# A change to a kernel

A Trainium2 kernel in raw Bass. Each change is traced through the code before it is run; then its result is given, and at the end why.

## The inputs

From the reference program:

~~~python
kernel_name = 'mk_decoder_preln_d1_seqx_r4_0e44dd'
~~~

The reference program's inputs, by name, type and shape:

~~~text
x: float32 [4, 512, 256]
ctx_768: float32 [4, 512, 192]
L0_attn_Wq: float32 [256, 256]
L0_attn_Wk: float32 [256, 256]
L0_attn_Wv: float32 [256, 256]
L0_attn_Wo: float32 [256, 256]
L0_attn_bo: float32 [256]
L0_xattn_Wq: float32 [256, 256]
L0_xattn_bq: float32 [256]
L0_xattn_Wkv: float32 [192, 512]
L0_xattn_bkv: float32 [512]
L0_xattn_Wo: float32 [256, 256]
L0_xattn_bo: float32 [256]
L0_ffn_gate_weight: float32 [8, 256]
L0_ffn_ln_gamma: float32 [256]
L0_ffn_ln_beta: float32 [256]
L0_ffn_wi: float32 [8, 256, 1024]
L0_ffn_wo: float32 [8, 1024, 256]
L0_ffn_conf_w1: float32 [128, 256]
L0_ffn_conf_b1: float32 [128]
L0_ffn_conf_w2: float32 [1, 128]
L0_ffn_conf_b2: float32 [1]
L0_ffn_comp_w: float32 [1, 256]
L0_ffn_comp_b: float32 [1]
~~~

## The kernel

This version passes the check below. Parts that the changes do not touch are left out, as marked.

~~~python
from contextlib import ExitStack
import concourse.bass as bass
from concourse import mybir
P = 128
F32 = mybir.dt.float32
BF16 = mybir.dt.bfloat16
I32 = mybir.dt.int32
ALU = mybir.AluOpType
ACT = mybir.ActivationFunctionType
AX_X = mybir.AxisListType.X
B, S, D = 4, 512, 256
DC = 192
H, HD = 16, 16
E, I, CAP = 8, 1024, 512
N_TOK = B * S
T = S // P
C = D // P
CK = DC // 2
G, GH = 4, 4
IC = I // P
EPS = 1e-5
SCALE = HD ** -0.5
SLOTS = E * CAP
Q_PARTS = (0, 0, 0, 1, 1, 2)
K_PARTS = (0, 1, 2, 0, 1, 0)
SROWS = HD * len(Q_PARTS)
NPB = 3
XROWS = SROWS + 2
C_PRE, C_MQ, C_MK, C_ID, C_REV, C_JUNK, C_COS, C_SIN = 0, 128, 256, 384, 512, 520, 524, 588
C_ALL = C_SIN + T * HD
SEGMENTS = [(a, 2 * pair + p) for pair in range(B // 2) for a in range(2) for p in range(2)]
JOBS = [(a, b, g) for a, b in SEGMENTS for g in range(G)]
SLOTS_OF_JOB = T * GH
AT_MAX, AT_MAX_MOVE = 20, 21
AT_EXP, AT_PV = 27, 31
AT_OT = AT_PV + SLOTS_OF_JOB + 2
AT_NORM = AT_OT + 1
N_SLOTS = SLOTS_OF_JOB * (len(JOBS) - 1) + AT_NORM + 1
N_S, N_E = 2, 3
PARTS_OF = {"lnx": 6, "lny": 6, "fin": 8, "xT": 2, "qk": 4, "v": 2, "rT": 5, "kc": 3, "vc": 2, "oT": 2, "o": 2, "yT": 2,
            "qc": 3, "tT": 2, "logit": 1, "rank": 1}
AHEAD = [(f, n) for f in (("lnx", 0), ("xT", 0), ("qk", 0), ("rT", 0), ("v", 0)) for n in range(PARTS_OF[f[0]])]
FILL = {}
def add_fills():
    def put(step, slot, f, every=1):
        for n in range(PARTS_OF[f[0]]):
            FILL.setdefault(min(step * SLOTS_OF_JOB + slot + n * every, N_SLOTS - 1), []).append((f, n))
# ... lines 48 to 76 left out
SPLIT_KINDS = ("rT", "kc", "qc")
NO_BANK = ("lnx", "lny", "fin")
S_USES = ([(h, tiles) for h in range(GH) for tiles in ((3,), (0, 2), (1,))],
          [(h, (q,)) for h in range(GH) for q in range(T)])
def at_slot(slot, stage):
    j, n = divmod(slot - stage, SLOTS_OF_JOB)
    return (JOBS[j], n) if 0 <= j < len(JOBS) else (None, n)
def job_at(slot, stage):
    j, n = at_slot(slot, stage)
    return j if n == 0 else None
def scores_at(slot):
    j, n = at_slot(slot, 0)
    return [(j, k) for k in range(n * len(S_USES[j[0]]) // SLOTS_OF_JOB, (n + 1) * len(S_USES[j[0]]) // SLOTS_OF_JOB)] if j else []
def values_at(slot):
    j, n = at_slot(slot, AT_PV)
    rate = SLOTS_OF_JOB / (SLOTS_OF_JOB - 2)
    return [(j, k) for k in range(int((n - 2) * rate), int((n - 1) * rate))] if j and n >= 2 else []
def walk():
    for f, n in AHEAD:
        yield ("fill", f, n)
    for slot in range(N_SLOTS):
        yield ("slot", slot)
        for f, n in FILL.get(slot, ()):
            yield ("fill", f, n)
class Counts:
    def __init__(self):
        self.ring, self.score, self.exp, self.split, self.norm, self.bias = {}, {}, {}, {}, {}, {}
# ... lines 104 to 127 left out
def build(nc, x, ctxT, consts, wqkv, wo, xwq, xwkv, xwo, bq, bk, rows5, gateT, wi, wo_e, out):
    cnt = Counts()
    spill = nc.dram_tensor("spill", [NPB, 3, P, S], BF16, kind="Internal")
    disp = nc.dram_tensor("disp", [SLOTS + N_TOK, D], F32, kind="Internal")
    ydram = nc.dram_tensor("ydram", [SLOTS, D], F32, kind="Internal")
    resid = nc.dram_tensor("resid", [B, S, D], F32, kind="Internal")
    with ExitStack() as stack:
        def sb(name, shape, dt=F32):
            return stack.enter_context(nc.sbuf_tensor(name, shape, dt))
        def sem(name):
            return stack.enter_context(nc.semaphore(name))
        def two(name):
            return [sem(name + "0"), sem(name + "1")]
        cst = sb("cst", [P, C_ALL - 3 * P])
        cosT = cst[:, C_COS - C_ID:C_COS - C_ID + T * HD].rearrange("p (t d) -> p t d", t=T)
        sinT = cst[:, C_SIN - C_ID:C_SIN - C_ID + T * HD].rearrange("p (t d) -> p t d", t=T)
        identf = cst[:, 0:P]
        cstb = sb("cstb", [P, 4 * P], BF16)
# ... lines 146 to 151 left out
        bq_sb = sb("bq_sb", [P, C])
        bk_sb = sb("bk_sb", [P, C])
        rows_sb = sb("rows_sb", [P, 5, D])
        bo_sb = [rows_sb[:, 0, :], rows_sb[:, 1, :]]
        bv_sb, gam_sb, bet_sb = (rows_sb[:, n, :] for n in (2, 3, 4))
        gate_sb = sb("gate_sb", [P, C, E])
        xb = [sb(f"xb{n}", [P, T, D]) for n in range(3)]
        xn = [sb("xn0", [P, T, D]), sb("xn1", [P, T, D])]
        tok = sb("tok", [P, T, D])
        xnT = sb("xnT", [P, C, S])
        ctx_sb = sb("ctx_sb", [CK, 2, S])
        rs = sb("rs", [P, 2, 2 * D])
        rot = sb("rot", [P, T, 2 * D])
        att = sb("att", [P, T, D])
        attT = sb("attT", [P, C, S])
        pv_sb = sb("pv_sb", [P, S])
        cst4 = pv_sb
        rem32 = sb("rem32", [P, 2, S])
        parts = sb("parts", [P, NPB, 3, S], BF16)
        V = [sb("v0", [P, T, H, 2 * HD]), sb("v1", [P, T, H, 2 * HD])]
        rsum = sb("rsum", [P, 2, T, GH])
        mx = sb("mx", [P, 2, GH, T])
        nmx = sb("nmx", [P, 2, 2, GH * T], BF16)
        mrow = sb("mrow", [2 * GH * T, 2, P], BF16)
        stats = sb("stats", [P, T, 6])
        mv = sb("mv", [P, T, 2])
# ... lines 178 to 188 left out
        count = sb("count", [P, E])
        small = sb("small", [P, 12, T])
        junk = sb("junk", [P, T])
        sidx = sb("sidx", [P, T], I32)
        gidx = sb("gidx", [P, B, T], I32)
        wtok = sb("wtok", [P, B, T])
        slab = sb("slab", [P, 8192 + 4 * 4096])
        prob = slab[:, 0:8192].rearrange("p (t h s) -> p t h s", t=T, h=GH)
        o = 8192
        def stack_view():
            nonlocal o
            o += 4096
            return slab[:, o - 4096:o].bitcast(BF16).rearrange("p (h s) -> p h s", h=H)
        qst = [stack_view(), stack_view()]
        kst = [stack_view(), stack_view()]
        o = 0
        def carve(n):
            nonlocal o
            o += n
            return slab[:, o - n:o]
        woe_sb = carve(2 * IC * D).rearrange("p (b c d) -> p b c d", b=2, c=IC)
        wi_sb = carve(2 * C * I).rearrange("p (b c d) -> p b c d", b=2, c=C)
        hT = carve(IC * CAP).rearrange("p (c s) -> p c s", c=IC)
        dsp = carve(2 * T * D).rearrange("p (b t d) -> p b t d", b=2, t=T)
        dspT = carve(2 * C * CAP).rearrange("p (b c s) -> p b c s", b=2, c=C)
        yb = carve(2 * T * D).rearrange("p (b t d) -> p b t d", b=2, t=T)
        yg = hT.rearrange("p c s -> p (c s)").rearrange("p (n d) -> p n d", n=16)
        rg = slab[:, o - 16 * D:o].rearrange("p (n d) -> p n d", n=16)
        ps = stack.enter_context(nc.psum_tensor("ps", [P, 8, S], F32))
        s_bank = [ps[:, n, :] for n in range(N_S)]
        e_bank = [ps[:, N_S + n, :] for n in range(N_E)]
        pv_bank = ps[:, 5, :]
        r_bank = [ps[:, n, :] for n in (6, 7)]
        d_cst, d_w, d_ctx, d_out, d_zero = (sem(n) for n in ("d_cst", "d_w", "d_ctx", "d_out", "d_zero"))
        d_wqkv = sem("d_wqkv")
        d_x = [sem(f"d_x{n}") for n in range(3)]
        c_ready, v_ready, z_ready = sem("c_ready"), sem("v_ready"), sem("z_ready")
        ring_full = two("ring_full")
        ring_moved = two("ring_moved")
        xn_ready = sem("xn_ready")
        bias_ready = sem("bias_ready")
        rot_ready = sem("rot_ready")
        hi_ready, mid_ready = sem("hi_ready"), sem("mid_ready")
        rem_ready, lo_ready = sem("rem_ready"), sem("lo_ready")
        d_spill = [sem(f"d_spill{n}") for n in range(NPB)]
        d_q = [[sem(f"d_q{p}{c}") for c in range(C)] for p in range(2)]
        d_k = [[sem(f"d_k{p}{c}") for c in range(C)] for p in range(2)]
        s_full, s_free = sem("s_full"), sem("s_free")
        mx_ready = sem("mx_ready")
        d_max = [[sem(f"d_max{p}{g}") for g in range(G)] for p in range(2)]
        e_full, e_done = sem("e_full"), sem("e_done")
        pv_full, pv_moved = sem("pv_full"), sem("pv_moved")
        res_ready, d_res = sem("res_ready"), two("d_res")
        tokg_ready, tok_ready = sem("tokg_ready"), sem("tok_ready")
        ez_ready, oh_ready = sem("ez_ready"), sem("oh_ready")
        idx_ready, d_scat = sem("idx_ready"), sem("d_scat")
        chain = sem("chain")
        t_full, t_free, h_full, h_free, y_full, y_free = (sem(n) for n in ("t_full", "t_free", "h_full", "h_free", "y_full", "y_free"))
        d_wi, d_wo, d_dsp, d_y = two("d_wi"), two("d_wo"), two("d_dsp"), two("d_y")
        d_rg, d_yg = sem("d_rg"), [sem(f"d_yg{n}") for n in range(16)]
        o_ready = sem("o_ready")
        block = stack.enter_context(nc.Block())
        def wait(eng, s, value):
            if value > 0:
                eng.wait_ge(s, value)
        def wait_credit(eng, s, value):
            eng.wait_ge(s, value + 1)
        def full(eng, name):
            n = cnt.ring[name]
            eng.wait_ge(ring_full[n % 2], n // 2 + 1)
        def bank(name):
            return r_bank[cnt.ring[name] % 2]
        def filled(ins, name):
            ins.then_inc(ring_full[cnt.ring[name] % 2], 1)
        def moved(eng, *names):
            for n in (0, 1):
                wait(eng, ring_moved[n], max([cnt.ring[name] // 2 + 1 for name in names if cnt.ring[name] % 2 == n], default=0))
        def ring_uses(n):
            return (len(cnt.ring) + 1 - n) // 2
        def moves(ins, name):
            ins.then_inc(ring_moved[cnt.ring[name] % 2], 1)
        def stack_full(a, b):
            return ((b // 2) * 2 + a + 1) * 16 * len(Q_PARTS)
        def max_rows_sent(j):
            a, b, g = j
            return ((b // 2) * 2 + a) * 32 + 32
        @block.sync
        def _(sp):
            def stack_places(f):
                p = f[1] % 2
                if f[0] == "rT":
                    return [(qst[p], d_q[p][0], 0, 0), (kst[p], d_k[p][0], 0, 0), (qst[p], d_q[p][1], 1, 0), (kst[p], d_k[p][1], 1, 0)]
                stk, sems = (kst[p], d_k[p]) if f[0] == "kc" else (qst[p], d_q[p])
                return [(stk, sems[c], c, 1) for c in range(C)]
            def load_w(e, par):
                sp.dma_start(wi_sb[:, par, :, :], wi[e].rearrange("(c p) n -> p c n", p=P)).then_inc(d_wi[par], 16)
                sp.dma_start(woe_sb[:, par, :, :], wo_e[e].rearrange("(c p) n -> p c n", p=P)).then_inc(d_wo[par], 16)
            sent = []
            def stack_part(f, n):
                places = stack_places(f)
                if n < len(places):
                    k = cnt.split[f + (n,)]
                    sp.wait_ge(lo_ready, k + 1)
                    if k >= NPB:
                        sp.wait_ge(*sent[k - NPB])
                    sp.dma_start(spill[k % NPB].rearrange("j p n -> p j n"), parts[:, k % NPB, :, :]).then_inc(d_spill[k % NPB], 16)
                if n > 0:
                    k = cnt.split[f + (n - 1,)]
                    stk, done, c, a = places[n - 1]
                    sp.wait_ge(d_spill[k % NPB], 16 * (k // NPB + 1))
                    for i, j in enumerate(Q_PARTS if stk in qst else K_PARTS):
                        sp.dma_start(stk[16 * i:16 * i + 16, 8 * c:8 * c + 8, :],
                                     spill[k % NPB, j].rearrange("(h d) n -> d h n", h=8)).then_inc(done, 16)
                    sent.append((done, stack_full(a, f[1])))
            def max_job(j):
# ... lines 304 to 306 left out
                for part in range(2):
                    sp.dma_start(qst[b % 2][SROWS + part:SROWS + part + 1, GH * g:GH * g + GH, :].rearrange("p h (t c) -> p (h t) c", c=P),
                                 mrow[16 * part:16 * part + 16, k % 2, :]).then_inc(d_max[b % 2][g], 16)
            def load_rows(b):
                sp.dma_start(xb[b % 3][:, :, :], x[b].rearrange("(t p) d -> p t d", p=P)).then_inc(d_x[b % 3], 16)
            def load_ctx(b):
                sp.dma_start(ctx_sb[:, :, :], ctxT[b].rearrange("(c p) n -> p c n", p=CK)).then_inc(d_ctx, 16)
            def fill(f, n):
                kind, b = f[0:2]
                if kind in SPLIT_KINDS:
                    stack_part(f, n)
                if f == ("oT", B - 1, 1) and n == 0:
                    sp.wait_ge(pv_full, len(JOBS))
                    for par in range(2):
                        load_w(par, par)
                if kind == "vc" and n == 1 and b + 1 < B:
                    full(sp, ("vc", b, 1))
                    load_ctx(b + 1)
                if kind == "rank":
                    sp.wait_ge(res_ready, b + 1)
                    sp.dma_start(resid[b].rearrange("(t p) d -> p t d", p=P), xn[b % 2][:, :, :]).then_inc(d_res[b % 2], 16)
                    if b + 3 < B:
                        load_rows(b + 3)
# ... lines 330 to 341 left out
            load_rows(2)
            sp.wait_ge(z_ready, 1)
            for n in range(E):
                sp.dma_start(disp[n * CAP:(n + 1) * CAP, :].rearrange("(t p) d -> p t d", p=P),
                             tok[:, :, :]).then_inc(d_zero, 16)
            for w in walk():
                if w[0] == "fill":
# ... lines 349 to 351 left out
            def load_slots(e, par):
                sp.dma_start(dsp[:, par, :, :], disp[bass.ds(e * CAP, CAP), :].rearrange("(t p) d -> p t d", p=P)).then_inc(d_dsp[par], 16)
            for n in (0, 1):
                sp.wait_ge(ring_full[n], ring_uses(n))
            sp.wait_ge(d_scat, B * T * 16)
            for par in range(2):
                load_slots(par, par)
            with sp.Fori(0, E // 2) as u:
                for par in range(2):
                    wait_credit(sp, y_free, u * 4 + 2 * par + 2)
                    sp.dma_start(ydram[bass.ds(u * (2 * CAP) + par * CAP, CAP), :].rearrange("(t p) d -> p t d", p=P),
                                 yb[:, par, :, :]).then_inc(d_y[par], 16)
                    load_w((u * 2 + (par + 2)) % E, par)
                    load_slots((u * 2 + (par + 2)) % E, par)
            for par in range(2):
                wait_credit(sp, d_y[par], 8 * E)
            for b in range(B):
                sp.dma_start(rg[:, 4 * b:4 * b + 4, :], resid[b].rearrange("(t p) d -> p t d", p=P)).then_inc(d_rg, 16)
            for b in range(B):
                sp.wait_ge(o_ready, 4 * b + 4)
                sp.dma_start(out[b].rearrange("(t p) d -> p t d", p=P), rg[:, 4 * b:4 * b + 4, :]).then_inc(d_out, 16)
            sp.wait_ge(d_out, 16 * B)
            for par in range(2):
                for d in (d_wi, d_wo, d_dsp):
                    sp.wait_ge(d[par], 8 * E + 16)
        @block.gpsimd
        def _(pool):
            pool.memset(tok[:, :, :], 0.0).then_inc(z_ready, 1)
            pool.memset(onesb[:, :], 1.0).then_inc(c_ready, 1)
            pool.memset(count[:, :], 0.0).then_inc(c_ready, 1)
            for v in V:
                pool.memset(v[:, :, :, HD:2 * HD], 1.0).then_inc(v_ready, 1)
            pool.wait_ge(v_ready, 2)
            pool.memset(kst[0][SROWS:XROWS, :, :], 1.0).then_inc(v_ready, 1)
            pool.wait_ge(v_ready, 3)
            pool.memset(kst[1][SROWS:XROWS, :, :], 1.0).then_inc(v_ready, 1)
            pool.wait_ge(v_ready, 4)
            def add_bias(a, b):
                f = ("lnx", "lny")[a], b
                pool.wait_ge(xn_ready, (cnt.norm[f] + 1) * T)
                pool.wait_ge(d_w, 16 * 8)
                for t in range(T):
                    ins = pool.tensor_tensor(xb[b % 3][:, t, :], xb[b % 3][:, t, :], bo_sb[a], ALU.add)
                ins.then_inc(bias_ready, 1)
            def fill(f, n):
                kind, b = f[0:2]
                if kind == "lnx" and n == 5:
                    add_bias(0, b)
                if kind == "lny" and n == 5:
                    add_bias(1, b)
                if kind == "qk":
                    moved(pool, f + (n,))
                    pool.tensor_tensor(rot[:, n, :], rot[:, n, :], rs[:, n % 2, :], ALU.add).then_inc(rot_ready, 1)
                if kind in SPLIT_KINDS and n > 0:
                    k = cnt.split[f + (n - 1,)]
                    pool.wait_ge(mid_ready, k + 1)
                    pool.tensor_tensor(parts[:, k % NPB, 2, :], rem32[:, k % 2, :], parts[:, k % NPB, 1, :], ALU.subtract).then_inc(lo_ready, 1)
                if kind == "fin" and n == 7:
                    for t in range(T):
                        pool.wait_ge(tokg_ready, b * T + t + 1)
                        pool.tensor_tensor(tok[:, t, :], tok[:, t, :], bet_sb, ALU.add).then_inc(tok_ready, 1)
                    pool.tensor_tensor(xn[b % 2][:, :, :], xn[b % 2][:, :, :], xb[b % 3][:, :, :], ALU.add).then_inc(res_ready, 1)
                if kind == "rank":
                    pool.wait_ge(idx_ready, b + 1)
                    pool.wait_ge(d_zero, 16 * E)
                    for t in range(T):
                        pool.indirect_dma_start(disp[:, :], bass.IndirectOffsetOnAxis(ap=sidx[:, t:t + 1], axis=0),
                                                tok[:, t, :], None).then_inc(d_scat, 16)
            for w in walk():
                if w[0] == "fill":
                    fill(*w[1:])
            for par in range(2):
                wait_credit(pool, d_y[par], 8 * E)
            for n in range(16):
                pool.indirect_dma_start(yg[:, n, :], None, ydram[:, :],
                                        bass.IndirectOffsetOnAxis(ap=gidx[:, n // T, n % T:n % T + 1], axis=0)).then_inc(d_yg[n], 16)
        @block.scalar
        def _(act):
            def move(name, dst, func=ACT.Copy, src=None, **kw):
                full(act, name)
                moves(act.activation(dst, bank(name) if src is None else src, func, **kw), name)
            def exp(j, m):
                kt, h = divmod(m, GH)
                q0 = kt * P if j[0] == 0 else 0
                n = cnt.exp[j, m]
                act.wait_ge(e_full, n + 1)
                act.activation(prob[:, kt, h, q0:S], e_bank[n % N_E][:, q0:S], ACT.Exp, scale=SCALE).then_inc(e_done, 1)
            def split(f, n):
                bias = {"kc": bk_sb, "qc": bq_sb}.get(f[0])
                if bias is not None:
                    act.wait_ge(d_w, 16 * 8)
                if n < PARTS_OF[f[0]] - 1:
                    k = cnt.split[f + (n,)]
                    wait(act, d_spill[k % NPB], 16 * (k // NPB))
                    full(act, f + (n,))
                    if bias is None:
                        ins = act.activation(parts[:, k % NPB, 0, :], bank(f + (n,)), ACT.Copy)
                    else:
                        ins = act.activation(parts[:, k % NPB, 0, :], bank(f + (n,)), ACT.Identity, bias=bias[:, n:n + 1])
                    ins.then_inc(hi_ready, 1)
                if n > 0:
                    k = cnt.split[f + (n - 1,)]
                    moved(act, f + (n - 1,))
                    act.activation(parts[:, k % NPB, 1, :], rem32[:, k % 2, :], ACT.Copy).then_inc(mid_ready, 1)
            def fill(f, n):
                kind, b = f[0:2]
                if kind in ("xT", "yT", "tT"):
                    move(f + (n,), xnT[:, n, :])
                if kind == "oT":
                    move(f + (n,), attT[:, n, :])
                if kind == "v":
                    name = f + (n,)
                    move(name, V[b % 2][:, 2 * n:2 * n + 2, :, 0:HD], src=bank(name).rearrange("p (t h d) -> p t h d", t=2, h=H))
                if kind in SPLIT_KINDS:
                    split(f, n)
                if kind == "logit":
                    moved(act, f + (0,))
                    act.activation(ez[:, :, :], z[:, :, :], ACT.Exp).then_inc(ez_ready, 1)
            for w in walk():
                if w[0] == "fill":
                    fill(*w[1:])
                else:
                    slot = w[1]
                    if job_at(slot, AT_PV + SLOTS_OF_JOB):
                        j = job_at(slot, AT_PV + SLOTS_OF_JOB)
                        act.wait_ge(pv_full, JOBS.index(j) + 1)
                        if JOBS.index(j) > 0:
                            full(act, ("ot", JOBS[JOBS.index(j) - 1]))
                        act.activation(pv_sb[:, :], pv_bank, ACT.Copy).then_inc(pv_moved, 1)
                    j, n = at_slot(slot, AT_EXP)
                    if j:
                        exp(j, n)
            with act.Fori(0, E // 2) as u:
                for par in range(2):
                    for c in range(C):
                        act.wait_ge(t_full, u * 4 + par * 2 + c + 1)
                        act.activation(dspT[:, par, c, :], ps[:, c, :], ACT.Copy).then_inc(t_free, 1)
                    for n in range(IC):
                        act.wait_ge(h_full, u * (2 * IC) + par * IC + n + 1)
                        act.activation(hT[:, n, :], ps[:, 2 + n % 4, :], ACT.Gelu).then_inc(h_free, 1)
        @block.tensor
        def _(pe):
            def take(name, *reads):
                for n in (0, 1):
                    counts = [cnt.ring[r] // 2 + 1 for r in reads if cnt.ring[r] % 2 == n]
                    counts += [cnt.ring[name] // 2] * (cnt.ring[name] % 2 == n)
                    wait(pe, ring_moved[n], max(counts, default=0))
                return bank(name)
            def turn(name, src, ready=None, value=None, reads=()):
                dst = take(name, *reads)
                for t in range(T):
                    if ready is not None:
                        pe.wait_ge(ready, value + t + 1)
                    mm = pe.transpose(dst[:, t * P:(t + 1) * P], src(t), identf)
                filled(mm, name)
            def product(dst, n_chunks, lhsT, rhs):
                for c in range(n_chunks):
                    mm = pe.matmul(dst, lhsT(c), rhs(c), start=(c == 0), stop=(c == n_chunks - 1))
                return mm
            def score(j, n):
                a, b, g = j
                p = b % 2
                hh, tiles = S_USES[a][n]
                h = GH * g + hh
                k = cnt.score[j, n]
                wait(pe, s_free, k - N_S + 1)
                dst, o = s_bank[k % N_S], 0
                for qt in tiles:
                    w = (qt + 1) * P if a == 0 else S
                    mm = pe.matmul(dst[:, o:o + w], qst[p][0:SROWS, h, qt * P:(qt + 1) * P], kst[p][0:SROWS, h, 0:w],
                                   start=True, stop=True)
                    if a == 0:
                        mm = pe.matmul(dst[:, o + w - P:o + w], identb, maskqb, start=False, stop=True, skip_group_check=True)
                    o += w
                mm.then_inc(s_full, 1)
            def score_T(j, m):
                a, b, g = j
                kt, hh = divmod(m, GH)
                h, p = GH * g + hh, b % 2
                n = cnt.exp[j, m]
                if m == 0:
                    pe.wait_ge(d_max[p][g], max_rows_sent(j))
                wait(pe, e_done, n - N_E + 1)
                q0 = kt * P if a == 0 else 0
                dst = e_bank[n % N_E]
                mm = pe.matmul(dst[:, q0:S], kst[p][0:XROWS, h, kt * P:(kt + 1) * P], qst[p][0:XROWS, h, q0:S], start=True, stop=True)
                if a == 0:
                    mm = pe.matmul(dst[:, q0:q0 + P], identb, maskkb, start=False, stop=True, skip_group_check=True)
                mm.then_inc(e_full, 1)
            def values(j, m):
                a, b, g = j
                kt, hh = divmod(m, GH)
                if m == 0:
                    wait(pe, pv_moved, JOBS.index(j))
# ... lines 546 to 548 left out
                q0 = kt * P if a == 0 else 0
                mm = pe.matmul(pv_bank[32 * hh:32 * hh + 32, q0:S], V[b % 2][:, kt, GH * g + hh, :], prob[:, kt, hh, q0:S],
                               start=(kt == 0), stop=True, skip_group_check=True)
                if m == SLOTS_OF_JOB - 1:
                    mm.then_inc(pv_full, 1)
            def turn_max(j):
                name = ("max", j)
# ... lines 556 to 577 left out
            def fill(f, n):
                kind, b = f[0:2]
                p = b % 2
                if kind in ("xT", "yT"):
                    turn(f + (n,), lambda t: xn[p][:, t, n * P:(n + 1) * P], xn_ready, T * cnt.norm["lnx" if kind == "xT" else "lny", b])
                if kind == "tT":
                    turn(f + (n,), lambda t: tok[:, t, n * P:(n + 1) * P], tok_ready, b * T)
                if kind == "oT":
                    turn(f + (n,), lambda t: att[:, t, n * P:(n + 1) * P], reads=(("ot", (f[2], b, G - 1)),))
                if kind == "qk":
                    pe.wait_ge(d_wqkv, 16)
                    dst = take(f + (n,), ("xT", b, 0), ("xT", b, 1))
                    filled(product(dst, C, lambda c: xnT[:, c, n * P:(n + 1) * P], lambda c: wqkv_sb[:, c, 0:2 * D]), f + (n,))
                if kind == "rT" and n < 4:
                    j = (0, 2, 1, 3)[n]
                    turn(f + (n,), lambda t: rot[:, t, j * P:(j + 1) * P], rot_ready, b * T)
                if kind == "kc" and n < C:
                    pe.wait_ge(d_ctx, 16 * b + 16)
                    pe.wait_ge(d_w, 16 * 8)
                    dst = take(f + (n,))
                    filled(product(dst, 2, lambda c: xwkv_sb[:, c, n * P:(n + 1) * P], lambda c: ctx_sb[:, c, :]), f + (n,))
                if kind == "qc" and n < C:
                    dst = take(f + (n,), ("yT", b, 0), ("yT", b, 1))
                    filled(product(dst, C, lambda c: xwq_sb[:, c, n * P:(n + 1) * P], lambda c: xnT[:, c, :]), f + (n,))
                if kind in ("v", "vc", "o"):
                    chunks, lhs, rhs, reads = {
                        "v": (C, xnT, wqkv_sb[:, :, 2 * D:3 * D], ()),
                        "vc": (2, ctx_sb, xwkv_sb[:, :, D:2 * D], ()),
                        "o": (C, attT, wo_sb[f[-1] % 2], (("oT",) + f[1:] + (0,), ("oT",) + f[1:] + (1,))),
                    }[kind]
                    dst = take(f + (n,), *reads)
                    for i in range(2):
                        t = 2 * n + i
                        mm = product(dst[:, i * D:(i + 1) * D], chunks, lambda c: lhs[:, c, t * P:(t + 1) * P], lambda c: rhs[:, c, :])
                    filled(mm, f + (n,))
                if kind == "logit":
                    dst = take(f + (0,), ("tT", b, 0), ("tT", b, 1))
                    for t in range(T):
                        mm = product(dst[:, t * E:(t + 1) * E], C, lambda c: xnT[:, c, t * P:(t + 1) * P], lambda c: gate_sb[:, c, :])
                    filled(mm, f + (0,))
                if kind == "rank":
                    dst = take(f + (0,))
                    pe.wait_ge(oh_ready, b + 1)
                    oh = onehotb[:, :, :].rearrange("p t e -> p (t e)")
                    pe.matmul(dst[:, 0:T * E], prefb, oh, start=True, stop=True, skip_group_check=True)
                    for k in range(1, T):
                        pe.matmul(dst[:, k * E:T * E], onesb[:, :], oh[:, 0:(T - k) * E], start=False, stop=True, skip_group_check=True)
                    for t in range(T):
                        mm = pe.matmul(dst[:, T * E:(T + 1) * E], onesb[:, :], oh[:, t * E:(t + 1) * E], start=False,
                                       stop=True, skip_group_check=True)
                    filled(mm, f + (0,))
            for s in (h_free, y_free):
                pe.sem_inc(s, 1)
            pe.wait_ge(d_cst, 32)
            pe.wait_ge(c_ready, 4)
            pe.wait_ge(v_ready, 4)
            for w in walk():
                if w[0] == "fill":
                    fill(*w[1:])
                else:
                    slot_work(w[1])
            def turn_slots(par, loads, used):
                pe.wait_ge(d_dsp[par], loads)
                for c in range(C):
                    if used is not None:
                        pe.wait_ge(t_free, used + c)
                    for t in range(T):
                        mm = pe.transpose(ps[:, c, :][:, t * P:(t + 1) * P], dsp[:, par, t, c * P:(c + 1) * P], identf)
                    mm.then_inc(t_full, 1)
            pe.wait_ge(s_free, len(cnt.score))
            turn_slots(0, 16, None)
            pe.wait_ge(e_done, len(cnt.exp))
            for n in (0, 1):
                pe.wait_ge(ring_moved[n], ring_uses(n))
            with pe.Fori(0, E // 2) as u:
                for par in range(2):
                    pe.wait_ge(t_free, u * 4 + 2 * par + 2)
                    pe.wait_ge(d_wi[par], u * 16 + 16)
                    for n in range(IC):
                        k = par * IC + n
                        wait_credit(pe, h_free, u * (2 * IC) + max(k - 3, 0))
                        product(ps[:, 2 + n % 4, :], C, lambda c: wi_sb[:, par, c, n * P:(n + 1) * P],
                                lambda c: dspT[:, par, c, :]).then_inc(h_full, 1)
                    turn_slots(1 - par, (u + par) * 16 + 16, u * 4 + 2 * par + 1)
                    pe.wait_ge(d_wo[par], u * 16 + 16)
                    wait_credit(pe, h_free, u * (2 * IC) + (par + 1) * IC)
                    for half in range(2):
                        k = 2 * par + half
                        wait_credit(pe, y_free, u * 4 + max(k - 1, 0))
                        for i in range(2):
                            t = 2 * half + i
                            mm = product(r_bank[half][:, i * D:(i + 1) * D], IC, lambda n: hT[:, n, t * P:(t + 1) * P],
                                         lambda n: woe_sb[:, par, n, :])
                        mm.then_inc(y_full, 1)
        @block.vector
        def _(dve):
            links = [0]
            def link(ins):
                links[0] += 1
                ins.then_inc(chain, 1)
                dve.wait_ge(chain, links[0])
# ... lines 679 to 684 left out
            def rsqrt_end(dst):
                newton_step(dst)
                newton_step(dst)
# ... lines 688 to 692 left out
            def norm_part(f, n, extra=None):
# ... lines 694 to 705 left out
                if n in (4, 5):
                    for t in (2 * n - 8, 2 * n - 7):
                        dve.tensor_scalar(xn[b % 2][:, t, :], xb[b % 3][:, t, :], mv[:, t, 0:1], rstd[:, t:t + 1],
                                          ALU.subtract, ALU.mult).then_inc(xn_ready, 1)
            def rope(f, t):
                name = f + (t,)
# ... lines 712 to 747 left out
            def negate(j):
# ... lines 749 to 752 left out
                dve.scalar_tensor_tensor(out=nmx[:, par, 1, :], in0=m, scalar=-1.0, in1=nmx[:, par, 0, :],
                                         op0=ALU.mult, op1=ALU.subtract).then_inc(mx_ready, 1)
            def max_rows(j):
                k = JOBS.index(j)
                full(dve, ("max", j))
                if k >= 2:
                    a, b, g = JOBS[k - 2]
                    dve.wait_ge(d_max[b % 2][g], max_rows_sent(JOBS[k - 2]))
                moves(dve.tensor_copy(mrow[:, k % 2, :], bank(("max", j)).bitcast(BF16)[0:2 * GH * T, 0:P]), ("max", j))
            def normalise(j):
                a, b, g = j
                k = JOBS.index(j) % 2
                full(dve, ("ot", j))
                src = bank(("ot", j)).rearrange("p (t h d) -> p t h d", t=T, h=GH)
                link(dve.reciprocal(rsum[:, k, :, :], src[:, :, :, HD:HD + 1].rearrange("p t h o -> p t (h o)")))
                for t in range(T):
                    i = dve.tensor_tensor(att[:, t, g * GH * HD:(g + 1) * GH * HD].rearrange("p (h d) -> p h d", h=GH), src[:, t, :, 0:HD],
                                          rsum[:, k, t, :].rearrange("p (h o) -> p h o", o=1).to_broadcast([P, GH, HD]), ALU.mult)
                moves(i, ("ot", j))
# ... lines 772 to 784 left out
            def col(k):
                return small[:, k, :]
            def wide(k):
                return small[:, k, :].rearrange("p (t o) -> p t o", o=1).to_broadcast([P, T, E])
            rev = cst[:, C_REV - C_ID:C_REV - C_ID + E].rearrange("p (o e) -> p o e", o=1).to_broadcast([P, T, E])
            TOP, LAST, DEN, PROB, RANK, KEEP, BASE, KRANK, DIFF, PICK = range(10)
# ... lines 791 to 810 left out
            def fill(f, n):
                kind, b = f[0:2]
                if kind == "lnx" and n == 0:
                    dve.wait_ge(d_x[b % 3], 16 * (b // 3) + 16)
                if kind == "lny" and n == 4:
                    wait(dve, d_res[b % 2], 16 * (b // 2))
                if kind in ("lnx", "lny"):
                    norm_part(f, n)
                if kind == "qk":
                    rope(f, n)
                if kind == "kc":
                    dve.wait_ge(d_w, 16 * 8)
                if kind in SPLIT_KINDS and n < PARTS_OF[kind] - 1:
                    split(f, n)
                if kind == "vc":
                    full(dve, f + (n,))
                    src = bank(f + (n,)).rearrange("p (t h d) -> p t h d", t=2, h=H)
                    for i in range(2):
                        ins = dve.tensor_tensor(V[b % 2][:, 2 * n + i, :, 0:HD], src[:, i, :, :],
                                                bv_sb.rearrange("p (h d) -> p h d", h=H), ALU.add)
                    moves(ins, f + (n,))
                if kind == "o":
                    dve.wait_ge(bias_ready, cnt.bias[("lnx", "lny")[f[2]], b] + 1)
                    full(dve, f + (n,))
                    rows = xb[b % 3][:, 2 * n:2 * n + 2, :]
                    moves(dve.tensor_tensor(rows, bank(f + (n,)).rearrange("p (t d) -> p t d", t=2), rows, ALU.add), f + (n,))
                    moved(dve, f + (n,))
                if kind == "fin" and n < 3:
                    norm_part(f, n)
                if kind == "fin" and n == 3:
                    norm_part(f, n)
                    link(dve.tensor_tensor(rsq[:, :], rstd[:, :], rstd[:, :], ALU.mult))
                    link(dve.tensor_tensor(var2[:, :], rsq[:, :], mv[:, :, 1], ALU.mult))
                if kind == "fin" and n == 4:
                    rsqrt_start(rstd2[:, :], var2[:, :])
                if kind == "fin" and n == 5:
                    rsqrt_end(rstd2[:, :])
                if kind == "fin" and n == 6:
                    norm_part(f, 4)
                    norm_part(f, 5)
                if kind == "fin" and n == 7:
                    dve.wait_ge(d_w, 16 * 8)
                    if b == 0:
                        dve.wait_ge(d_zero, 16 * E)
                    dve.wait_ge(xn_ready, (cnt.norm[f] + 1) * T)
                    wait(dve, d_scat, b * (16 * T))
                    for t in range(T):
                        dve.scalar_tensor_tensor(out=tok[:, t, :], in0=xn[b % 2][:, t, :], scalar=rstd2[:, t:t + 1], in1=gam_sb,
                                                 op0=ALU.mult, op1=ALU.mult).then_inc(tokg_ready, 1)
                if kind == "logit":
                    route_logits(f)
                if kind == "rank":
                    route_ranks(f)
# ... lines 864 to 876 left out
                        if n == len(S_USES[j[0]]) - 1:
                            negate(j)
                    if job_at(slot, AT_MAX_MOVE):
                        max_rows(job_at(slot, AT_MAX_MOVE))
                    if job_at(slot, AT_NORM):
                        normalise(job_at(slot, AT_NORM))
            with dve.Fori(0, E // 2) as u:
                for par in range(2):
                    wait_credit(dve, d_y[par], u * 16)
                    for half in range(2):
                        k = 2 * par + half
                        dve.wait_ge(y_full, u * 4 + k + 1)
                        dve.tensor_copy(yb[:, par, 2 * half:2 * half + 2, :],
                                        r_bank[half].rearrange("p (t d) -> p t d", t=2)).then_inc(y_free, 1)
            dve.wait_ge(d_rg, 16 * B)
            for n in range(16):
                dve.wait_ge(d_yg[n], 16)
                dve.scalar_tensor_tensor(out=rg[:, n, :], in0=yg[:, n, :], scalar=wtok[:, n // T, n % T:n % T + 1], in1=rg[:, n, :],
                                         op0=ALU.mult, op1=ALU.add).then_inc(o_ready, 1)
    return nc
def kernel(**inputs):
    import numpy as np
    import concourse.bacc as bacc
    from concourse import mybir as mb
    from concourse.bass_utils import run_bass_kernel_spmd
    f = np.float32
    def get(name):
        return np.asarray(inputs[name])
    consts = np.zeros((P, C_ALL), f)
    i = np.arange(P)
# ... lines 907 to 936 left out
    args = [nc.dram_tensor("in_" + k, a.shape, mb.dt.from_np(a.dtype), kind="ExternalInput").ap() for k, a in arrays.items()]
    args.append(nc.dram_tensor("out_0", (B, S, D), F32, kind="ExternalOutput").ap())
# ... lines 939 to 942 left out
~~~

## The check

Each version is built for the chip and then run in the instruction-level simulator with its race detector on. The run must end, and the outputs must be finite and agree with the reference within bounds. A version can fail by a data race, a semaphore race, a deadlock, NaN or inf, wrong values, a read of memory that it has not written, or a refusal by the build. The simulator fills memory that was never written with NaN and refuses most reads of bytes that still belong to an earlier tile.

## Change 1, to the kernel above

~~~diff
--- before.py
+++ after.py
@@ -3,6 +3,7 @@
 from concourse import mybir
 P = 128
 F32 = mybir.dt.float32
+F32R = mybir.dt.float32r
 BF16 = mybir.dt.bfloat16
 I32 = mybir.dt.int32
 ALU = mybir.AluOpType
@@ -36,7 +37,7 @@
 AT_OT = AT_PV + SLOTS_OF_JOB + 2
 AT_NORM = AT_OT + 1
 N_SLOTS = SLOTS_OF_JOB * (len(JOBS) - 1) + AT_NORM + 1
-N_S, N_E = 2, 3
+N_S, N_E = 3, 2
 PARTS_OF = {"lnx": 6, "lny": 6, "fin": 8, "xT": 2, "qk": 4, "v": 2, "rT": 5, "kc": 3, "vc": 2, "oT": 2, "o": 2, "yT": 2,
             "qc": 3, "tT": 2, "logit": 1, "rank": 1}
 AHEAD = [(f, n) for f in (("lnx", 0), ("xT", 0), ("qk", 0), ("rT", 0), ("v", 0)) for n in range(PARTS_OF[f[0]])]
@@ -155,20 +156,17 @@
         bo_sb = [rows_sb[:, 0, :], rows_sb[:, 1, :]]
         bv_sb, gam_sb, bet_sb = (rows_sb[:, n, :] for n in (2, 3, 4))
         gate_sb = sb("gate_sb", [P, C, E])
-        xb = [sb(f"xb{n}", [P, T, D]) for n in range(3)]
         xn = [sb("xn0", [P, T, D]), sb("xn1", [P, T, D])]
         tok = sb("tok", [P, T, D])
         xnT = sb("xnT", [P, C, S])
         ctx_sb = sb("ctx_sb", [CK, 2, S])
         rs = sb("rs", [P, 2, 2 * D])
-        rot = sb("rot", [P, T, 2 * D])
         att = sb("att", [P, T, D])
         attT = sb("attT", [P, C, S])
         pv_sb = sb("pv_sb", [P, S])
         cst4 = pv_sb
         rem32 = sb("rem32", [P, 2, S])
         parts = sb("parts", [P, NPB, 3, S], BF16)
-        V = [sb("v0", [P, T, H, 2 * HD]), sb("v1", [P, T, H, 2 * HD])]
         rsum = sb("rsum", [P, 2, T, GH])
         mx = sb("mx", [P, 2, GH, T])
         nmx = sb("nmx", [P, 2, 2, GH * T], BF16)
@@ -192,28 +190,37 @@
         sidx = sb("sidx", [P, T], I32)
         gidx = sb("gidx", [P, B, T], I32)
         wtok = sb("wtok", [P, B, T])
-        slab = sb("slab", [P, 8192 + 4 * 4096])
-        prob = slab[:, 0:8192].rearrange("p (t h s) -> p t h s", t=T, h=GH)
-        o = 8192
-        def stack_view():
-            nonlocal o
-            o += 4096
-            return slab[:, o - 4096:o].bitcast(BF16).rearrange("p (h s) -> p h s", h=H)
-        qst = [stack_view(), stack_view()]
-        kst = [stack_view(), stack_view()]
-        o = 0
-        def carve(n):
-            nonlocal o
-            o += n
-            return slab[:, o - n:o]
-        woe_sb = carve(2 * IC * D).rearrange("p (b c d) -> p b c d", b=2, c=IC)
-        wi_sb = carve(2 * C * I).rearrange("p (b c d) -> p b c d", b=2, c=C)
-        hT = carve(IC * CAP).rearrange("p (c s) -> p c s", c=IC)
-        dsp = carve(2 * T * D).rearrange("p (b t d) -> p b t d", b=2, t=T)
-        dspT = carve(2 * C * CAP).rearrange("p (b c s) -> p b c s", b=2, c=C)
-        yb = carve(2 * T * D).rearrange("p (b t d) -> p b t d", b=2, t=T)
-        yg = hT.rearrange("p c s -> p (c s)").rearrange("p (n d) -> p n d", n=16)
-        rg = slab[:, o - 16 * D:o].rearrange("p (n d) -> p n d", n=16)
+        with ExitStack() as attention:
+            def sba(name, shape, dt=F32):
+                return attention.enter_context(nc.sbuf_tensor(name, shape, dt))
+            prob = sba("prob", [P, T, GH, S])
+            qst = [sba(f"qst{p}", [P, H, S], BF16) for p in range(2)]
+            kst = [sba(f"kst{p}", [P, H, S], BF16) for p in range(2)]
+            V = [sba(f"v{p}", [P, T, H, 2 * HD]) for p in range(2)]
+            xb = [sba(f"xb{n}", [P, T, D]) for n in range(3)]
+            rot = sba("rot", [P, T, 2 * D])
+        with ExitStack() as experts:
+            def sbe(name, shape, dt=F32):
+                return experts.enter_context(nc.sbuf_tensor(name, shape, dt))
+            w_raw = sbe("w_raw", [P, 2, 2 * C * I])
+            sbe("under_w_hi", [P, 2, 2 * C * I])
+            h_all = sbe("h_all", [P, IC, CAP])
+            sbe("under_h_hi", [P, IC, CAP])
+            dsp = sbe("dsp", [P, 2, T, D])
+            yb = sbe("yb", [P, 2, T, D])
+        w_lo = sb("w_lo", [P, 2, 2 * C * I], F32R)
+        w_hi = sb("w_hi", [P, 2, 2 * C * I], F32R)
+        h_lo = sb("h_lo", [P, IC, CAP], F32R)
+        h_hi = sb("h_hi", [P, IC, CAP], F32R)
+        sb("under_rows", [P, 4, T, D])
+        x_hi = sb("x_hi", [P, 2, C, CAP], F32R)
+        x_lo = sb("x_lo", [P, 2, C, CAP], F32R)
+        yg = prob[:, 0:2, :, :].rearrange("p t h s -> p (t h s)").rearrange("p (n d) -> p n d", n=16)
+        rg = prob[:, 2:4, :, :].rearrange("p t h s -> p (t h s)").rearrange("p (n d) -> p n d", n=16)
+        def wi_of(w, par):
+            return w[:, par, 0:C * I].rearrange("p (c d) -> p c d", c=C)
+        def wo_of(w, par):
+            return w[:, par, C * I:2 * C * I].rearrange("p (c d) -> p c d", c=IC)
         ps = stack.enter_context(nc.psum_tensor("ps", [P, 8, S], F32))
         s_bank = [ps[:, n, :] for n in range(N_S)]
         e_bank = [ps[:, N_S + n, :] for n in range(N_E)]
@@ -243,6 +250,8 @@
         ez_ready, oh_ready = sem("ez_ready"), sem("oh_ready")
         idx_ready, d_scat = sem("idx_ready"), sem("d_scat")
         chain = sem("chain")
+        h_hi_ready = sem("h_hi_ready")
+        w_hi_ready, w_lo_ready, x_hi_ready, h_split = (sem(n) for n in ("w_hi_ready", "w_lo_ready", "x_hi_ready", "h_split"))
         t_full, t_free, h_full, h_free, y_full, y_free = (sem(n) for n in ("t_full", "t_free", "h_full", "h_free", "y_full", "y_free"))
         d_wi, d_wo, d_dsp, d_y = two("d_wi"), two("d_wo"), two("d_dsp"), two("d_y")
         d_rg, d_yg = sem("d_rg"), [sem(f"d_yg{n}") for n in range(16)]
@@ -281,8 +290,8 @@
                 stk, sems = (kst[p], d_k[p]) if f[0] == "kc" else (qst[p], d_q[p])
                 return [(stk, sems[c], c, 1) for c in range(C)]
             def load_w(e, par):
-                sp.dma_start(wi_sb[:, par, :, :], wi[e].rearrange("(c p) n -> p c n", p=P)).then_inc(d_wi[par], 16)
-                sp.dma_start(woe_sb[:, par, :, :], wo_e[e].rearrange("(c p) n -> p c n", p=P)).then_inc(d_wo[par], 16)
+                sp.dma_start(wi_of(w_raw, par), wi[e].rearrange("(c p) n -> p c n", p=P)).then_inc(d_wi[par], 16)
+                sp.dma_start(wo_of(w_raw, par), wo_e[e].rearrange("(c p) n -> p c n", p=P)).then_inc(d_wo[par], 16)
             sent = []
             def stack_part(f, n):
                 places = stack_places(f)
@@ -376,9 +385,9 @@
                     sp.wait_ge(d[par], 8 * E + 16)
         @block.gpsimd
         def _(pool):
-            pool.memset(tok[:, :, :], 0.0).then_inc(z_ready, 1)
             pool.memset(onesb[:, :], 1.0).then_inc(c_ready, 1)
             pool.memset(count[:, :], 0.0).then_inc(c_ready, 1)
+            pool.memset(tok[:, :, :], 0.0).then_inc(z_ready, 1)
             for v in V:
                 pool.memset(v[:, :, :, HD:2 * HD], 1.0).then_inc(v_ready, 1)
             pool.wait_ge(v_ready, 2)
@@ -386,6 +395,9 @@
             pool.wait_ge(v_ready, 3)
             pool.memset(kst[1][SROWS:XROWS, :, :], 1.0).then_inc(v_ready, 1)
             pool.wait_ge(v_ready, 4)
+            def weights_low(par, n):
+                q = slice(n * I, (n + 1) * I)
+                pool.tensor_tensor(w_lo[:, par, q], w_raw[:, par, q], w_hi[:, par, q].bitcast(F32), ALU.subtract).then_inc(w_lo_ready, 1)
             def add_bias(a, b):
                 f = ("lnx", "lny")[a], b
                 pool.wait_ge(xn_ready, (cnt.norm[f] + 1) * T)
@@ -406,6 +418,10 @@
                     k = cnt.split[f + (n - 1,)]
                     pool.wait_ge(mid_ready, k + 1)
                     pool.tensor_tensor(parts[:, k % NPB, 2, :], rem32[:, k % 2, :], parts[:, k % NPB, 1, :], ALU.subtract).then_inc(lo_ready, 1)
+                if f == ("fin", B - 1) and n == 0:
+                    for k in range(4):
+                        pool.wait_ge(w_hi_ready, k + 1)
+                        weights_low(0, k)
                 if kind == "fin" and n == 7:
                     for t in range(T):
                         pool.wait_ge(tokg_ready, b * T + t + 1)
@@ -420,6 +436,11 @@
             for w in walk():
                 if w[0] == "fill":
                     fill(*w[1:])
+            with pool.Fori(0, E // 2) as u:
+                for par in range(2):
+                    for k in range(4):
+                        pool.wait_ge(w_hi_ready, u * 8 + par * 4 + 5 + k)
+                        weights_low(1 - par, k)
             for par in range(2):
                 wait_credit(pool, d_y[par], 8 * E)
             for n in range(16):
@@ -453,8 +474,16 @@
                     k = cnt.split[f + (n - 1,)]
                     moved(act, f + (n - 1,))
                     act.activation(parts[:, k % NPB, 1, :], rem32[:, k % 2, :], ACT.Copy).then_inc(mid_ready, 1)
+            def weights_high(par, n):
+                q = slice(n * I, (n + 1) * I)
+                act.activation(w_hi[:, par, q], w_raw[:, par, q], ACT.Copy).then_inc(w_hi_ready, 1)
             def fill(f, n):
                 kind, b = f[0:2]
+                if f == ("fin", B - 1) and n == 0:
+                    act.wait_ge(d_wi[0], 16)
+                    act.wait_ge(d_wo[0], 16)
+                    for k in range(4):
+                        weights_high(0, k)
                 if kind in ("xT", "yT", "tT"):
                     move(f + (n,), xnT[:, n, :])
                 if kind == "oT":
@@ -481,14 +510,22 @@
                     j, n = at_slot(slot, AT_EXP)
                     if j:
                         exp(j, n)
+            def slots_high(par):
+                for c in range(C):
+                    act.activation(x_hi[:, par, c, :], ps[:, c, :], ACT.Copy).then_inc(x_hi_ready, 1)
+            act.wait_ge(t_full, C)
+            slots_high(0)
             with act.Fori(0, E // 2) as u:
                 for par in range(2):
-                    for c in range(C):
-                        act.wait_ge(t_full, u * 4 + par * 2 + c + 1)
-                        act.activation(dspT[:, par, c, :], ps[:, c, :], ACT.Copy).then_inc(t_free, 1)
                     for n in range(IC):
                         act.wait_ge(h_full, u * (2 * IC) + par * IC + n + 1)
-                        act.activation(hT[:, n, :], ps[:, 2 + n % 4, :], ACT.Gelu).then_inc(h_free, 1)
+                        act.activation(h_all[:, n, :], ps[:, 2 + n % 4, :], ACT.Gelu).then_inc(h_free, 1)
+                    act.wait_ge(t_full, u * (2 * C) + (par + 2) * C)
+                    slots_high(1 - par)
+                    for k in range(4):
+                        if k % 2 == 0:
+                            act.wait_ge((d_wi, d_wo)[k // 2][1 - par], (u + par) * 16 + 16)
+                        weights_high(1 - par, k)
         @block.tensor
         def _(pe):
             def take(name, *reads):
@@ -530,6 +567,7 @@
                 h, p = GH * g + hh, b % 2
                 n = cnt.exp[j, m]
                 if m == 0:
+                    pe.wait_ge(v_ready, 4)
                     pe.wait_ge(d_max[p][g], max_rows_sent(j))
                 wait(pe, e_done, n - N_E + 1)
                 q0 = kt * P if a == 0 else 0
@@ -630,7 +668,6 @@
                 pe.sem_inc(s, 1)
             pe.wait_ge(d_cst, 32)
             pe.wait_ge(c_ready, 4)
-            pe.wait_ge(v_ready, 4)
             for w in walk():
                 if w[0] == "fill":
                     fill(*w[1:])
@@ -649,25 +686,34 @@
             pe.wait_ge(e_done, len(cnt.exp))
             for n in (0, 1):
                 pe.wait_ge(ring_moved[n], ring_uses(n))
+            def product3(dst, chunks, lhsT_hi, lhsT_lo, rhs_hi, rhs_lo):
+                k = 0
+                for c in range(chunks):
+                    for lhsT, rhs in ((lhsT_hi, rhs_hi), (lhsT_hi, rhs_lo), (lhsT_lo, rhs_hi)):
+                        k += 1
+                        mm = pe.matmul(dst, lhsT(c), rhs(c), start=(k == 1), stop=(k == 3 * chunks))
+                return mm
             with pe.Fori(0, E // 2) as u:
                 for par in range(2):
                     pe.wait_ge(t_free, u * 4 + 2 * par + 2)
-                    pe.wait_ge(d_wi[par], u * 16 + 16)
+                    pe.wait_ge(w_lo_ready, u * 8 + par * 4 + 2)
                     for n in range(IC):
                         k = par * IC + n
                         wait_credit(pe, h_free, u * (2 * IC) + max(k - 3, 0))
-                        product(ps[:, 2 + n % 4, :], C, lambda c: wi_sb[:, par, c, n * P:(n + 1) * P],
-                                lambda c: dspT[:, par, c, :]).then_inc(h_full, 1)
+                        product3(ps[:, 2 + n % 4, :], C,
+                                 lambda c: wi_of(w_hi, par)[:, c, n * P:(n + 1) * P], lambda c: wi_of(w_lo, par)[:, c, n * P:(n + 1) * P],
+                                 lambda c: x_hi[:, par, c, :], lambda c: x_lo[:, par, c, :]).then_inc(h_full, 1)
                     turn_slots(1 - par, (u + par) * 16 + 16, u * 4 + 2 * par + 1)
-                    pe.wait_ge(d_wo[par], u * 16 + 16)
-                    wait_credit(pe, h_free, u * (2 * IC) + (par + 1) * IC)
+                    pe.wait_ge(w_lo_ready, u * 8 + par * 4 + 4)
+                    pe.wait_ge(h_split, u * (2 * IC) + (par + 1) * IC)
                     for half in range(2):
                         k = 2 * par + half
                         wait_credit(pe, y_free, u * 4 + max(k - 1, 0))
                         for i in range(2):
                             t = 2 * half + i
-                            mm = product(r_bank[half][:, i * D:(i + 1) * D], IC, lambda n: hT[:, n, t * P:(t + 1) * P],
-                                         lambda n: woe_sb[:, par, n, :])
+                            mm = product3(r_bank[half][:, i * D:(i + 1) * D], IC,
+                                          lambda n: h_hi[:, n, t * P:(t + 1) * P], lambda n: h_lo[:, n, t * P:(t + 1) * P],
+                                          lambda n: wo_of(w_hi, par)[:, n, :], lambda n: wo_of(w_lo, par)[:, n, :])
                         mm.then_inc(y_full, 1)
         @block.vector
         def _(dve):
@@ -880,8 +926,21 @@
                         max_rows(job_at(slot, AT_MAX_MOVE))
                     if job_at(slot, AT_NORM):
                         normalise(job_at(slot, AT_NORM))
+            def slots_low(par, c):
+                dve.tensor_tensor(x_lo[:, par, c, :], ps[:, c, :], x_hi[:, par, c, :].bitcast(F32), ALU.subtract).then_inc(t_free, 1)
+            for c in range(C):
+                dve.wait_ge(x_hi_ready, c + 1)
+                slots_low(0, c)
             with dve.Fori(0, E // 2) as u:
                 for par in range(2):
+                    for n in range(IC):
+                        wait_credit(dve, h_free, u * (2 * IC) + par * IC + n + 1)
+                        dve.tensor_copy(h_hi[:, n, :], h_all[:, n, :]).then_inc(h_hi_ready, 1)
+                        dve.wait_ge(h_hi_ready, u * (2 * IC) + par * IC + n + 1)
+                        dve.tensor_tensor(h_lo[:, n, :], h_all[:, n, :], h_hi[:, n, :].bitcast(F32), ALU.subtract).then_inc(h_split, 1)
+                    for c in range(C):
+                        dve.wait_ge(x_hi_ready, u * (2 * C) + (par + 1) * C + c + 1)
+                        slots_low(1 - par, c)
                     wait_credit(dve, d_y[par], u * 16)
                     for half in range(2):
                         k = 2 * par + half
~~~

### Trace

1. The diff in order.
- F32R is named; N_S, N_E go from 2, 3 to 3, 2, so s_bank is banks 0-2 and e_bank banks 3-4.
- xb, rot, V and slab move into a closed `attention` stack. w_raw, h_all, dsp and yb sit in a closed `experts` stack. w_lo, w_hi, h_lo, h_hi, under_rows, x_hi and x_lo stay on the outer stack. yg and rg become views of prob.
- Five semaphores are added, and load_w targets w_raw.
- Pool: memset order, weights_low, a new Fori. ACT: weights_high, slots_high, gelu into h_all.
- PE: the v_ready wait moves into score_T, and product3 uses new counts. DVE: slots_low and the h split.

2. Byte map per partition, from base X, taking the closed stacks to reuse addresses.
- Attention: prob 0-32768, qst0 to 49152, qst1 to 65536, kst0 to 81920, kst1 to 98304, V0 to 106496, V1 to 114688, xb0 to 118784, xb1 to 122880, xb2 to 126976, rot to 135168.
- Experts: w_raw and w_lo 0-32768 (parity 0 is 0-16384, parity 1 is 16384-32768), w_hi 32768-65536, h_all and h_lo 65536-81920, h_hi to 98304, dsp to 106496, yb to 114688, x_hi to 122880, x_lo to 131072.
- The old total was 98304 + 12288 + 8192 + 16384 = 135168, the same as now, so space does not change.

3. Does the first weight load hit live prob? `sp.wait_ge(pv_full, len(JOBS))` precedes it, and prob's last readers are the values matmuls. ACT's write of w_hi parity 0 over qst0 follows `act.wait_ge(d_wi[0], 16)`, which sits behind that same wait. PE matmuls complete in program order, so the score reads are over.

4. x_hi parity 0 lies on xb0, which batch 3 uses (3 % 3 = 0). Its last read is Pool's add into xn with res_ready. SP waits `res_ready, b + 1` = 4 before it loads slots. PE transposes only after d_dsp, and ACT waits t_full 2. Ordered. x_lo on xb2 and half of rot is later still.

5. PSUM banks. PE waits s_free for every score, then e_done, then the ring counts. Bank 5 is first written at n = 3, after t_free >= 2. That needs DVE, hence x_hi_ready, hence ACT past its last pv copy. Clean.

6. Slot counts. t_full is 2 before the loop. Trip (0,0) brings 4 and ACT waits (0+2)*2 = 4; (0,1): 6 and 6; (3,1): 12+6 = 18 and 2+16 = 18. DVE's x_hi_ready waits are 3, 4 at (0,0) and 17, 18 at (3,1), matching 2+16 increments. t_free reaches 2 before the loop, and PE asks 2, then 4, up to 16. x_hi[1-par] is overwritten only after t_full, which follows the products that read it.

7. The hidden split. h_free carries one credit, so DVE's `wait_credit(..., n + 1)` is >= n+2, met by gelu n. h_hi_ready separates the copy from the subtract, which the same-engine read needs. h_split is 8 at the end of trip (0,0), and PE waits 8; the last is 64. gelu of the next expert overwrites h_lo only after h_full, behind the previous y matmuls. No cycle appears: DVE's h loop needs only ACT, and PE's y product needs only DVE's h loop and Pool.

8. Weights. At (0,0) ACT converts parity 1 with d_wi[1] >= 16. At (0,1) it converts parity 0 with d_wi[0] >= 32, whose load was issued after y_free for expert 0. Pool waits w_hi_ready 5..8, then 9..12, up to 33..36. PE waits w_lo_ready 2, 4, 6, 8, up to 30, 32. Chunks 0-1 are wi (2048 elements), 2-3 are wo. The in-place subtract matches element by element.

9. Operands. Both matmul sides are F32R and their bytes are written through F32R views by ACT, DVE or Pool. Pool touches SBUF only. slots_low takes one PSUM input. Each output is 512 or 256 fp32 columns, within a bank. v_ready is now waited before the first score_T, the first reader of the ones rows, and before any values matmul reads V's ones. Row scores read only 0:SROWS.

10. The tail: is w_raw quiet when rg and yg are written? rg = prob[:, 2:4], bytes 16384-32768, exactly w_raw parity 1. At u = 3, par = 1 SP issues the yb store, then `load_w((u * 2 + (par + 2)) % E, par)` = load_w(1, 1), which writes those bytes. Next come load_slots, `wait_credit(sp, d_y[par], 8 * E)` and the rg loads from resid. d_y[1] counts the yb stores, the last of them issued before load_w(1, 1), so it does not cover the weights.

11. Does another wait cover it? ACT's last weights_high is for parity 0, with d_wi[0] >= 80; for d_wi[1] its highest wait is (3+0)*16+16 = 64, while the wrapped load raises it to 80. SP's own `sp.wait_ge(d[par], 8 * E + 16)` comes after d_out. Formerly rg lay at slab elements 14336-18432, on dspT and yb, away from load destinations. Both DMAs leave from SP, but the Trainium skill's DMA page states that sharing a queue or engine does not order their writes; only the completion semaphore does. Two unordered writes to one range follow: batches 0-1 of rg against wi[1], batches 2-3 against wo_e[1].

12. yg is parity 0, bytes 0-16384. Pool's last four weights_low(0, k) bring w_lo_ready to 36, while PE waits for at most 32 and Pool never waits on it. The gathers follow behind d_y alone, so their writes are also not ordered after the subtract's completion. This is a second, weaker hole of the same sort. The parity 0 load itself is covered through ACT's 80 and w_hi_ready.

13. Weighing: the mainline counters hold, and hidden lines do not reach the tail. The missing d_wi[1] and d_wo[1] wait before the rg load is there on every schedule; wrong values in rg would be its consequence if the weights landed last. A race report on w_raw/rg at the end is forecast, with the yg overlap as a second candidate. The remaining doubt is whether the detector treats same-queue DMAs as ordered.

Verdict before the run: it fails with a data race (chance of passing: 12 in 100).

### Result

The version failed with a data race.

~~~text
RaceCondition: Single-core race (core 0)
WRITE(prob) without proper synchronization with prior op WRITE(w_raw) that updates d_wi1 to 80, but this WRITE only waited on d_wi1 >= 64. Both are SDMA packets (numbered per (queue, engine) ring, over the whole run, in the order their producers registered them): prior is packets on HWDGE queue of SP (qSPDynamicHW) engines 0,1,2,3,4,5,6,7,8,9,10,11,12,13,14,15 (#354 on engine 0); current is packets on HWDGE queue of SP (qSPDynamicHW) engines 0,1,2,3,4,5,6,7,8,9,10,11,12,13,14,15 (#357 on engine 0): same ring (engine 0), but no packet from #354 up to (not including) #357 carries DMB or WB, and  [cut]
Prior Instruction I-568 :  SP DMACopy out=[dt.float32@w_raw_set+4096:[[8192, 128], [1024, 2], [1, 1024]], R64[SP_bcreg0_lo:SP_bcreg0_hi]] in=[dt.float32@in_wi_set:R[SP_tmp_566][[1024, 128], [131072, 2], [1, 1024]], R64[SP_bcreg0_lo:SP_bcreg0_hi]] queue=qSPDynamicHW mode=Copy oob_is_err=True cce_op=AluOpType.bypass single_packet=False ant_dge_precooked=True  update:S[d_wi1]+=16
Current Instruction I-581 :  SP DMACopy wait:S[d_y1]>=65 out=[dt.float32@prob_set+4096:[[8192, 128], [256, 4], [1, 256]]] in=[dt.float32@resid_set:[[256, 128], [32768, 4], [1, 256]]] queue=qSPDynamicHW mode=Copy oob_is_err=True cce_op=AluOpType.bypass single_packet=False ant_dge_precooked=True  update:S[d_rg]+=16
  Fi
~~~

## Trying a fix

Steps 10 and 11 found it: I-568, the wrapped wi load, raises d_wi1 to 80, and I-581, an rg load, is ordered only after 64. The message is cut. SP needs both parity 1 waits; Pool's gathers need w_lo_ready at 36 for step 12's overlap.

~~~diff
--- before.py
+++ after.py
@@ -375,4 +375,6 @@
             for par in range(2):
                 wait_credit(sp, d_y[par], 8 * E)
+            for d in (d_wi, d_wo):
+                sp.wait_ge(d[1], 8 * E + 16)
             for b in range(B):
                 sp.dma_start(rg[:, 4 * b:4 * b + 4, :], resid[b].rearrange("(t p) d -> p t d", p=P)).then_inc(d_rg, 16)
@@ -444,4 +446,5 @@
             for par in range(2):
                 wait_credit(pool, d_y[par], 8 * E)
+            pool.wait_ge(w_lo_ready, 4 * E + 4)
             for n in range(16):
                 pool.indirect_dma_start(yg[:, n, :], None, ydram[:, :],
~~~

Each parity 1 weight semaphore receives five loads, so 80 is reached and the rg writes follow both weight writes. Pool makes 4 + 32 subtracts, so 36 is reached before the gathers, and ACT's waits for 80 already cover the parity 0 loads. No wait depends on later work, so no cycle appears. The remaining risk is a fault at the end or a wrong value that the race hid. Chance of passing: 86 in 100.

The patched version passed the check.

The run bears out that the patch removes the reported race, which the wait on `d_wi[1]` answers; the wait on `d_wo[1]` answers the same overlap for batches 2 and 3, which no message reported. The patched version was not run on a chip. The patch cures the fault: the `rg` loads now follow the landing of both weight loads. It gives up the overlap of those loads with the wrapped prefetch. The `w_lo_ready` hunk answers step 12, but no run tested it alone. SP's later waits for `d_wi[1]` and `d_wo[1]` become redundant.

## Why change 1 failed

The Trainium skill's DMA page gives the rule: DMAs through one engine are not ordered in their writes, and only the completion semaphore orders them. A chip could therefore keep late weights in `rg`, so this harms more than the checker (not run). Before the change, `rg` lay over `dspT` and `yb`, clear of the weight loads.

The trace in hindsight. The forecast was right, and steps 10 and 11 decided it.

Step 7 is false in "PE's y product needs only DVE's h loop and Pool": it also waits `wait_credit(pe, y_free, u * 4 + max(k - 1, 0))`, which DVE's copies of earlier halves meet, so the finding of no cycle stands.

The credit behind `d_y` and the increments of `s_free` (step 5) stand in left-out lines. Step 13 is therefore false in "hidden lines do not reach the tail": the tail's wait is for `d_y1` >= 65, and the four stores of parity 1 add only 64. The race does not turn on that credit.

The doubt of step 13 is settled: the checker does not take same-ring order as write order. Step 12's second hole, the `yg` gathers over Pool's last `weights_low(0, k)`, was not reported by any run. The patched version closes it by waiting for all of Pool's subtracts.

To carry over. When a buffer is moved onto bytes that an earlier DMA may still be writing, such as a wrapped prefetch, check that its first write is ordered after that DMA's full semaphore count; a wait on a store issued earlier on the same DMA queue does not cover it.
